# Rebalanced lookup counts, nine row slots, and top-MLP work regrouped into units with the last block split into two single-tile units

A Trainium2 kernel in raw Bass, reviewed for correctness before it was run.

## The reference

~~~python
import numpy as np
import jax
import jax.numpy as jnp
def _softmax(x, axis=-1):
    return jax.nn.softmax(x, axis=axis)
def _gelu(x):
    return jax.nn.gelu(x, approximate=True)
def _silu(x):
    return jax.nn.silu(x)
def _sigmoid(x):
    return jax.nn.sigmoid(x)
def _layernorm(x, axis=-1, eps=1e-05):
    m = jnp.mean(x, axis=axis, keepdims=True)
    v = jnp.var(x, axis=axis, keepdims=True)
    return (x - m) / jnp.sqrt(v + eps)
def _scatter_add(tgt, idx, src, axis=0):
    return tgt.at[idx].add(src)
def _segment_sum(src, seg, n):
    return jax.ops.segment_sum(src, seg, n)
kernel_name = 'mk_dlrm_tower_d1_rec_r8_f79c23'
def setup_inputs(seed: int=0):
    np.random.seed(seed)
    _w = jnp.asarray
    def _rec_inputs():
        import jax
        import jax.numpy as jnp
        _tk = jax.random.key(seed)
        ids = jnp.stack([jax.random.randint(jax.random.fold_in(_tk, 200 + f), (2048,), 0, v, jnp.int32) for f, v in enumerate([1000, 12500, 1000, 125000, 1250, 1000, 12500, 12500, 1000, 1250, 1250, 1000, 1000, 1250, 12500, 1000, 12500, 1000, 12500, 12500, 1000, 1000, 1250, 1000, 1250, 1000])], axis=1)
        tbl_0 = 0.05 * jax.random.normal(jax.random.fold_in(_tk, 500 + 0), (1000, 128), jnp.float32)
        tbl_1 = 0.05 * jax.random.normal(jax.random.fold_in(_tk, 500 + 1), (12500, 128), jnp.float32)
        tbl_2 = 0.05 * jax.random.normal(jax.random.fold_in(_tk, 500 + 2), (1000, 128), jnp.float32)
        tbl_3 = 0.05 * jax.random.normal(jax.random.fold_in(_tk, 500 + 3), (125000, 128), jnp.float32)
        tbl_4 = 0.05 * jax.random.normal(jax.random.fold_in(_tk, 500 + 4), (1250, 128), jnp.float32)
        tbl_5 = 0.05 * jax.random.normal(jax.random.fold_in(_tk, 500 + 5), (1000, 128), jnp.float32)
        tbl_6 = 0.05 * jax.random.normal(jax.random.fold_in(_tk, 500 + 6), (12500, 128), jnp.float32)
        tbl_7 = 0.05 * jax.random.normal(jax.random.fold_in(_tk, 500 + 7), (12500, 128), jnp.float32)
        tbl_8 = 0.05 * jax.random.normal(jax.random.fold_in(_tk, 500 + 8), (1000, 128), jnp.float32)
        tbl_9 = 0.05 * jax.random.normal(jax.random.fold_in(_tk, 500 + 9), (1250, 128), jnp.float32)
        tbl_10 = 0.05 * jax.random.normal(jax.random.fold_in(_tk, 500 + 10), (1250, 128), jnp.float32)
        tbl_11 = 0.05 * jax.random.normal(jax.random.fold_in(_tk, 500 + 11), (1000, 128), jnp.float32)
        tbl_12 = 0.05 * jax.random.normal(jax.random.fold_in(_tk, 500 + 12), (1000, 128), jnp.float32)
        tbl_13 = 0.05 * jax.random.normal(jax.random.fold_in(_tk, 500 + 13), (1250, 128), jnp.float32)
        tbl_14 = 0.05 * jax.random.normal(jax.random.fold_in(_tk, 500 + 14), (12500, 128), jnp.float32)
        tbl_15 = 0.05 * jax.random.normal(jax.random.fold_in(_tk, 500 + 15), (1000, 128), jnp.float32)
        tbl_16 = 0.05 * jax.random.normal(jax.random.fold_in(_tk, 500 + 16), (12500, 128), jnp.float32)
        tbl_17 = 0.05 * jax.random.normal(jax.random.fold_in(_tk, 500 + 17), (1000, 128), jnp.float32)
        tbl_18 = 0.05 * jax.random.normal(jax.random.fold_in(_tk, 500 + 18), (12500, 128), jnp.float32)
        tbl_19 = 0.05 * jax.random.normal(jax.random.fold_in(_tk, 500 + 19), (12500, 128), jnp.float32)
        tbl_20 = 0.05 * jax.random.normal(jax.random.fold_in(_tk, 500 + 20), (1000, 128), jnp.float32)
        tbl_21 = 0.05 * jax.random.normal(jax.random.fold_in(_tk, 500 + 21), (1000, 128), jnp.float32)
        tbl_22 = 0.05 * jax.random.normal(jax.random.fold_in(_tk, 500 + 22), (1250, 128), jnp.float32)
        tbl_23 = 0.05 * jax.random.normal(jax.random.fold_in(_tk, 500 + 23), (1000, 128), jnp.float32)
        tbl_24 = 0.05 * jax.random.normal(jax.random.fold_in(_tk, 500 + 24), (1250, 128), jnp.float32)
        tbl_25 = 0.05 * jax.random.normal(jax.random.fold_in(_tk, 500 + 25), (1000, 128), jnp.float32)
        _rk = jax.random.fold_in(_tk, 7)
        r_dense_features = -0.000520686 + 1.00062 * jax.random.normal(jax.random.fold_in(_rk, 101), (2048, 128), jnp.float32)
        W_top1 = 0.0405887 * jax.random.normal(jax.random.fold_in(_tk, 801), (607, 512), jnp.float32)
        W_top2 = 0.0441942 * jax.random.normal(jax.random.fold_in(_tk, 802), (512, 256), jnp.float32)
        W_top3 = 0.0625 * jax.random.normal(jax.random.fold_in(_tk, 803), (256, 1), jnp.float32)
        b_top1 = jnp.zeros((512,), jnp.float32)
        b_top2 = jnp.zeros((256,), jnp.float32)
        return (r_dense_features, ids, tbl_0, tbl_1, tbl_2, tbl_3, tbl_4, tbl_5, tbl_6, tbl_7, tbl_8, tbl_9, tbl_10, tbl_11, tbl_12, tbl_13, tbl_14, tbl_15, tbl_16, tbl_17, tbl_18, tbl_19, tbl_20, tbl_21, tbl_22, tbl_23, tbl_24, tbl_25, W_top1, b_top1, W_top2, b_top2, W_top3)
    r_dense_features, ids, tbl_0, tbl_1, tbl_2, tbl_3, tbl_4, tbl_5, tbl_6, tbl_7, tbl_8, tbl_9, tbl_10, tbl_11, tbl_12, tbl_13, tbl_14, tbl_15, tbl_16, tbl_17, tbl_18, tbl_19, tbl_20, tbl_21, tbl_22, tbl_23, tbl_24, tbl_25, W_top1, b_top1, W_top2, b_top2, W_top3 = _rec_inputs()
    def _L0_rec_setup():
        import jax, jax.numpy as jnp
        import numpy as np
        NUM_SPARSE = 26
        EMBED_DIM = 128
        BATCH = 2048
        key = jax.random.key(seed)
        k1, k2 = jax.random.split(key)
        dense_features = jax.random.normal(k1, (BATCH, EMBED_DIM), dtype=jnp.float32)
        sparse_features = jax.random.normal(k2, (BATCH, NUM_SPARSE, EMBED_DIM), dtype=jnp.float32)
        return {'dense_features': dense_features, 'sparse_features': sparse_features}
    _L0_rec_all = _L0_rec_setup()
    _L0_rec_in = {k: v for k, v in _L0_rec_all.items() if k in ()}
    del _L0_rec_all
    return {'r_dense_features': r_dense_features, 'ids': ids, 'tbl_0': tbl_0, 'tbl_1': tbl_1, 'tbl_2': tbl_2, 'tbl_3': tbl_3, 'tbl_4': tbl_4, 'tbl_5': tbl_5, 'tbl_6': tbl_6, 'tbl_7': tbl_7, 'tbl_8': tbl_8, 'tbl_9': tbl_9, 'tbl_10': tbl_10, 'tbl_11': tbl_11, 'tbl_12': tbl_12, 'tbl_13': tbl_13, 'tbl_14': tbl_14, 'tbl_15': tbl_15, 'tbl_16': tbl_16, 'tbl_17': tbl_17, 'tbl_18': tbl_18, 'tbl_19': tbl_19, 'tbl_20': tbl_20, 'tbl_21': tbl_21, 'tbl_22': tbl_22, 'tbl_23': tbl_23, 'tbl_24': tbl_24, 'tbl_25': tbl_25, 'W_top1': W_top1, 'b_top1': b_top1, 'W_top2': W_top2, 'b_top2': b_top2, 'W_top3': W_top3}
def reference(r_dense_features, ids, tbl_0, tbl_1, tbl_2, tbl_3, tbl_4, tbl_5, tbl_6, tbl_7, tbl_8, tbl_9, tbl_10, tbl_11, tbl_12, tbl_13, tbl_14, tbl_15, tbl_16, tbl_17, tbl_18, tbl_19, tbl_20, tbl_21, tbl_22, tbl_23, tbl_24, tbl_25, W_top1, b_top1, W_top2, b_top2, W_top3):
    import jax
    import jax.numpy as jnp
    def _L0_rec_ref(dense_features, sparse_features):
        import jax, jax.numpy as jnp
        import numpy as np
        NUM_SPARSE = 26
        EMBED_DIM = 128
        BATCH = 2048
        F = NUM_SPARSE + 1
        combined = jnp.concatenate([dense_features[:, None, :], sparse_features], axis=1)
        interactions = jnp.einsum('bfd,bgd->bfg', combined, combined)
        iu, ju = jnp.triu_indices(F, k=1)
        interactions_flat = interactions[:, iu, ju]
        return jnp.concatenate([dense_features, interactions_flat], axis=1)
    e = jnp.stack([tbl_0[ids[:, 0]], tbl_1[ids[:, 1]], tbl_2[ids[:, 2]], tbl_3[ids[:, 3]], tbl_4[ids[:, 4]], tbl_5[ids[:, 5]], tbl_6[ids[:, 6]], tbl_7[ids[:, 7]], tbl_8[ids[:, 8]], tbl_9[ids[:, 9]], tbl_10[ids[:, 10]], tbl_11[ids[:, 11]], tbl_12[ids[:, 12]], tbl_13[ids[:, 13]], tbl_14[ids[:, 14]], tbl_15[ids[:, 15]], tbl_16[ids[:, 16]], tbl_17[ids[:, 17]], tbl_18[ids[:, 18]], tbl_19[ids[:, 19]], tbl_20[ids[:, 20]], tbl_21[ids[:, 21]], tbl_22[ids[:, 22]], tbl_23[ids[:, 23]], tbl_24[ids[:, 24]], tbl_25[ids[:, 25]]], axis=1)
    z = _L0_rec_ref(r_dense_features, e)
    z = z.reshape(z.shape[0], -1)
    h = jnp.concatenate([z, r_dense_features], axis=1)
    h = jnp.maximum(h @ W_top1 + b_top1, 0.0)
    h = jnp.maximum(h @ W_top2 + b_top2, 0.0)
    y = h @ W_top3
    return y
_drawn_inputs = setup_inputs
def setup_inputs(seed=0):
    import zlib
    import numpy as np
    out = dict(_drawn_inputs(seed))
    spreads = {'b_top1': (0.0, 0.1), 'b_top2': (0.0, 0.1)}
    factors = {}
    for name, (base, spread) in spreads.items():
        noise = np.random.default_rng([zlib.crc32(name.encode()), seed]).standard_normal(out[name].shape)
        drawn = base * np.exp(spread * noise) if base else spread * noise
        out[name] = jnp.asarray(drawn.astype(out[name].dtype))
    for name, factor in factors.items():
        out[name] = (out[name] * factor).astype(out[name].dtype)
    return out
~~~

## The kernel before

This version passed the check below.

~~~python
import numpy as np
import concourse.bass as bass
from concourse import mybir
from contextlib import ExitStack
BATCH, DIM, TABLES = 2048, 128, 26
VOCAB = [1000, 12500, 1000, 125000, 1250, 1000, 12500, 12500, 1000, 1250, 1250, 1000, 1000, 1250,
         12500, 1000, 12500, 1000, 12500, 12500, 1000, 1000, 1250, 1000, 1250, 1000]
FEATURES = TABLES + 1
PAIRS = FEATURES * (FEATURES - 1) // 2
HIDDEN1, HIDDEN2 = 512, 256
BLOCK_LOOKUPS = [8, 11, 10, 10, 10, 9, 9, 9]
LOOKUPS, FEWEST = max(BLOCK_LOOKUPS), min(BLOCK_LOOKUPS)
LOOKED_UP = [t for t in range(TABLES) if VOCAB[t] == 1000][:LOOKUPS]
ORDER = [t + 1 for t in LOOKED_UP] + [t + 1 for t in range(TABLES) if t not in LOOKED_UP] + [0]
GATHERED = [f - 1 for f in ORDER[FEWEST:-1]]
SIDE = FEATURES - 1
BAND = 5
BLOCK = 256
def pair_list():
    pairs = []
    for r0 in range(0, SIDE - 1, BAND):
        pairs += [(r, s) for r in range(r0, r0 + BAND) for s in range(r0 + BAND - 1, SIDE)]
    pairs.append((SIDE - 1, SIDE - 1))
    for i in range(BAND - 1):
        pairs += [(r0 + i, s) for r0 in range(0, SIDE - 1, BAND) for s in range(r0 + i, r0 + BAND - 1)]
    return pairs
def pair_rows():
    rows = []
    for r, s in pair_list():
        a, b = sorted((ORDER[r], ORDER[s + 1]))
        rows.append(DIM + a * FEATURES - a * (a + 1) // 2 + (b - a - 1))
    assert len(set(rows)) == PAIRS
    return rows
def dlrm_tower(nc, dense, ids_gathered, ids_looked_up, tables, w1_dense, w1_pairs, b1, w2, b2, w3, out):
    fp32, fp32r = mybir.dt.float32, mybir.dt.float32r
    i32, i16, u32 = mybir.dt.int32, mybir.dt.int16, mybir.dt.uint32
    ALU, ACT = mybir.AluOpType, mybir.ActivationFunctionType
    TILE = 128
    TILES = BATCH // TILE
    BLOCKS = BATCH // BLOCK
    def grouped(features):
        n = -(-len(features) // 4)
        return [features[len(features) * e // n:len(features) * (e + 1) // n] for e in range(n)]
    GROUP = [grouped(list(range(BLOCK_LOOKUPS[t * TILE // BLOCK], FEATURES))) for t in range(TILES)]
    GROUP_USES = [(t, e) for t in range(TILES) for e in range(len(GROUP[t]))]
    GROUP_NO = {use: n for n, use in enumerate(GROUP_USES)}
    ROW_SLOTS = 7
    CHUNKS = 8
    HALF = 16
    KCH = [128, 128, PAIRS - 256, DIM]
    N1, N2 = HIDDEN1 // 128, HIDDEN2 // 128
    HOTS = 8
    RAW, LIDS = 6, 4
    LOOKS = [(b, i) for b in range(BLOCKS) for i in range(BLOCK_LOOKUPS[b])]
    timed = []
    def at(time, *step):
        timed.append((time, len(timed), step))
    def look_time(k, h):
        b, i = LOOKS[k]
        return b - 1 + (i + h / 2) / BLOCK_LOOKUPS[b] + (0.02 if b else 0.0)
    def embed_time(t, e):
        return ((-0.35, 0.15, 0.65, 1.05, 1.6, 2.05)[t] if t < 6 else t / 2 - 0.6) + 0.24 * e / len(GROUP[t])
    for i in range(LOOKUPS):
        at(-1.6 + 0.1 * i if i >= RAW else -2.0 + i / 100, "load", i)
        at((-1.5, -1.3)[i] if i < 2 else -1.1 + 0.1 * i, "split", i)
    at(-0.55, "weights_load")
    for k in range(len(LOOKS)):
        at(look_time(k - LIDS, 1) + 0.002 if k >= LIDS else -1.995 + k / 100, "lids", k)
        for h in range(2):
            at(look_time(k - 1, h) + 0.001 if k >= 1 else -1.4 + h / 50, "hots", k, h)
            at(look_time(k, h), "look", k, h)
    for t in range(TILES):
        for e in range(len(GROUP[t])):
            at(embed_time(t, e), "embed", t, e)
        before = GROUP_NO[t, len(GROUP[t]) - 1] - ROW_SLOTS
        at(embed_time(*GROUP_USES[before]) + 0.001 if before >= 0 else -1.9, "drow", t)
        for n in (2 * t, 2 * t + 1):
            at(t // 2 + 0.03 + 0.33 * (t % 2) + 0.13 * (n % 2), "gram", n)
        at(t // 2 + 0.25 + 0.33 * (t % 2), "pairs", t)
    for j in range(6):
        at(0.2 + 0.06 * j, "weights", j)
    for u in range(BLOCKS):
        for c in range(2):
            at(u + 0.67 + 0.02 * c, "z", u, c)
        for n in range(N1):
            at(u + 0.75 + 0.08 * n, "l1", u, n)
        for n in range(N2):
            at(u + 1.09 + 0.07 * n, "l2", u, n)
        at(u + 1.26, "l3", u)
    STEPS = [step for _, _, step in sorted(timed)]
    def pair_of_looks(k):
        first = k - LOOKS[k][1] % 2
        return first, min(first + 1, k - LOOKS[k][1] + len([1 for b, _ in LOOKS if b == LOOKS[k][0]]) - 1)
    emb_bank_of, emb_before = {}, {}
    last_step = [None] * 3
    through = [-3, -2, -1]
    for now, s in enumerate(STEPS):
        if s[0] == "embed" or (s[0] == "look" and s[2] == 0 and pair_of_looks(s[1])[0] == s[1]):
            i = through.index(min(through))
            assert through[i] < now
            emb_bank_of[s], emb_before[s] = i, last_step[i]
            last_step[i] = s if s[0] == "embed" else ("look", pair_of_looks(s[1])[1], 1)
            through[i] = STEPS.index(last_step[i])
    mlp_uses = [s for s in STEPS if s[0] in ("z", "l1", "l2", "l3")]
    mlp_use = {s: i for i, s in enumerate(mlp_uses)}
    placed = {s: i + 1 for i, s in enumerate(s for s in STEPS if s[0] == "embed" or (
        s[0] == "look" and s[2] == 1 and pair_of_looks(s[1])[1] == s[1]))}
    over_raw = [s for s in placed if s[1] >= (BLOCK_LOOKUPS[0] if s[0] == "look" else 2)][0]
    ctx = ExitStack()
    with ctx:
        def sb(name, shape, dt=fp32):
            return ctx.enter_context(nc.sbuf_tensor(name, shape, dt))
        def sem(name):
            return ctx.enter_context(nc.semaphore(name))
        def banks(name, n):
            return [ctx.enter_context(nc.psum_tensor(f"{name}{i}", [128, 512], fp32)) for i in range(n)]
        ident = sb("ident", [128, 128])
        emb_at = nc.sbuf_base
        emb = sb("emb", [128, 2 * BLOCK, FEATURES])
        raw = nc.alloc_sbuf_tensor_at("raw", [128, RAW, CHUNKS * DIM], fp32, offset=emb_at + BLOCK * FEATURES * 4)
        room_at = nc.sbuf_base
        room = sb("room", [128, 2 * (N1 + 3) * BLOCK])
        h1h = nc.alloc_sbuf_tensor_at("h1h", [128, N1, BLOCK], fp32r, offset=room_at)
        h1l = nc.alloc_sbuf_tensor_at("h1l", [128, N1, BLOCK], fp32r, offset=room_at + N1 * BLOCK * 4)
        zh_at = room_at + 2 * N1 * BLOCK * 4
        zh = nc.alloc_sbuf_tensor_at("zh", [128, 3, BLOCK], fp32r, offset=zh_at)
        zl = nc.alloc_sbuf_tensor_at("zl", [128, 3, BLOCK], fp32r, offset=zh_at + 3 * BLOCK * 4)
        h2 = nc.alloc_sbuf_tensor_at("h2", [128, N2, BLOCK], fp32, offset=zh_at)
        w1_stage = nc.alloc_sbuf_tensor_at("w1_stage", [128, 5, HIDDEN1], fp32, offset=room_at)
        w2_stage = nc.alloc_sbuf_tensor_at("w2_stage", [128, N1, HIDDEN2], fp32, offset=room_at + 5 * HIDDEN1 * 4)
        rows = sb("rows", [128, ROW_SLOTS, 4, DIM])
        table_hl = sb("table_hl", [128, LOOKUPS, 2, CHUNKS * DIM], fp32r)
        hot = sb("hot", [128, HOTS, BLOCK], fp32r)
        lids = sb("lids", [128, LIDS, BLOCK], i16)
        dense_h = sb("dense_h", [128, 2, BLOCK], fp32r)
        dense_l = sb("dense_l", [128, 2, BLOCK], fp32r)
        w1h = sb("w1h", [128, 4, HIDDEN1], fp32r)
        w1l = sb("w1l", [128, 4, HIDDEN1], fp32r)
        w2h = sb("w2h", [128, N1, HIDDEN2], fp32r)
        w2l = sb("w2l", [128, N1, HIDDEN2], fp32r)
        pairs = sb("pairs", [128, 2, PAIRS])
        gram_sb = sb("gram_sb", [128, SIDE, 32])
        turned = sb("turned", [128, SIDE, 32])
        gather_ids = sb("gather_ids", [128, TILES, len(GATHERED)], i32)
        w3_sb = sb("w3_sb", [128, N2])
        b1_sb = sb("b1_sb", [128, N1])
        b2_sb = sb("b2_sb", [128, N2])
        row_number = sb("row_number", [128, CHUNKS])
        row_number_i = sb("row_number_i", [128, CHUNKS], i32)
        y_rows = sb("y_rows", [128, TILE])
        emb_ps = banks("emb_ps", 3)
        mix_ps = banks("mix_ps", 2)
        mlp_ps = banks("mlp_ps", 3)
        first_ids_in, ids_in = sem("first_ids_in"), sem("ids_in")
        rows_in = [sem(f"rows_in{s}") for s in range(ROW_SLOTS)]
        dense_in = [sem(f"dense_in{s}") for s in range(2)]
        raw_in = [sem(f"raw_in{s}") for s in range(RAW)]
        lids_in = [sem(f"lids_in{s}") for s in range(LIDS)]
        weights_in = sem("weights_in")
        y_out = sem("y_out")
        zeroed, const_ready = sem("zeroed"), sem("const_ready")
        hot_used = sem("hot_used")
        embeds_done = sem("embeds_done")
        grams_done = sem("grams_done")
        mlp_full = sem("mlp_full")
        table_high = sem("table_high")
        emb_placed = sem("emb_placed")
        gram_out = sem("gram_out")
        pairs_done = sem("pairs_done")
        z_high = sem("z_high")
        h1_high = sem("h1_high")
        h2_ready = sem("h2_ready")
        y_ready = sem("y_ready")
        w_high = sem("w_high")
        stage_zeroed, w1_sum = sem("stage_zeroed"), sem("w1_sum")
        mix_zeroed = sem("mix_zeroed")
        table_low = sem("table_low")
        hot_ready = sem("hot_ready")
        turn_done = sem("turn_done")
        dense_low = sem("dense_low")
        z_low = sem("z_low")
        h1_low = sem("h1_low")
        w_low = sem("w_low")
        block = ctx.enter_context(nc.Block())
        def wait(engine, semaphore, count):
            if count > 0:
                engine.wait_ge(semaphore, count)
        def run(parts):
            for what, *n in STEPS:
                if what in parts:
                    parts[what](*n)
        def emb_bank(use):
            return emb_ps[emb_bank_of[use]]
        def mlp_bank(use):
            return mlp_ps[mlp_use[use] % 3]
        def wait_emb_bank(engine, use):
            before = emb_before[use]
            if before is not None:
                what, n, e = before
                if what == "embed" and e == len(GROUP[n]) - 1:
                    engine.wait_ge(dense_low, n + 1)
                else:
                    engine.wait_ge(emb_placed, placed[before])
        def wait_mlp_bank(engine, use):
            if mlp_use[use] >= 3:
                what, u, *n = mlp_uses[mlp_use[use] - 3]
                if what == "z":
                    engine.wait_ge(z_low, 2 * u + n[0] + 1)
                elif what == "l1":
                    engine.wait_ge(h1_low, N1 * u + n[0] + 1)
                elif what == "l2":
                    engine.wait_ge(h2_ready, N2 * u + n[0] + 1)
                else:
                    engine.wait_ge(y_ready, u + 1)
        def samples(t):
            return slice(t % 4 * TILE, t % 4 * TILE + TILE)
        def dense_part(dense_x, t):
            return dense_x[:, t // 2 % 2, t % 2 * TILE:t % 2 * TILE + TILE]
        def z_part(z_x, bank, c):
            if c == 0:
                return z_x[:, 0:2, :], bank[:, :].rearrange("p (c s) -> p c s", c=2)
            return z_x[0:KCH[2], 2, :], bank[0:KCH[2], 0:BLOCK]
        @block.sync
        def _(sp):
            def load(i):
                wait(sp, table_low, i - RAW + 1)
                sp.dma_start(raw[:, i % RAW, :], tables[LOOKED_UP[i]].rearrange("(p c) d -> p (c d)", c=CHUNKS)) \
                    .then_inc(raw_in[i % RAW], 16)
                if i == 2:
                    sp.dma_start(gather_ids[:, 1:TILES, :], ids_gathered[:, 1:TILES, :]).then_inc(ids_in, 16)
            def load_lids(k):
                wait(sp, hot_ready, CHUNKS * (k - LIDS + 1))
                b, i = LOOKS[k]
                sp.dma_start(lids[:, k % LIDS, :],
                             ids_looked_up[i:i + 1, b * BLOCK:(b + 1) * BLOCK].to_broadcast([128, BLOCK])) \
                    .then_inc(lids_in[k % LIDS], 16)
            def drow(t):
                use = GROUP_NO[t, len(GROUP[t]) - 1]
                wait(sp, embeds_done, use - ROW_SLOTS + 1)
                sp.dma_start(rows[:, use % ROW_SLOTS, len(GROUP[t][-1]) - 1, :], dense[t * TILE:(t + 1) * TILE, :]) \
                    .then_inc(dense_in[t % 2], 16)
            def weights_load():
                sp.dma_start(w1_stage[:, 0, :], w1_pairs[0:128, :]).then_inc(weights_in, 16)
                sp.dma_start(w1_stage[:, 1, :], w1_pairs[128:256, :]).then_inc(weights_in, 16)
                sp.wait_ge(stage_zeroed, 1)
                sp.dma_start(w1_stage[0:KCH[2], 2, :], w1_pairs[256:PAIRS, :]).then_inc(weights_in, 16)
                sp.dma_start(w1_stage[:, 3, :], w1_dense[0:DIM, :]).then_inc(weights_in, 16)
                sp.dma_start(w1_stage[:, 4, :], w1_dense[DIM:2 * DIM, :]).then_inc(weights_in, 16)
                sp.dma_start(w2_stage[:, :, :], w2.rearrange("(c p) n -> p c n", p=128)).then_inc(weights_in, 16)
                sp.dma_start(w3_sb[:, :], w3).then_inc(weights_in, 16)
                sp.dma_start(b1_sb[:, :], b1).then_inc(weights_in, 16)
                sp.dma_start(b2_sb[:, :], b2).then_inc(weights_in, 16)
            sp.dma_start(gather_ids[:, 0, :], ids_gathered[:, 0, :]).then_inc(first_ids_in, 16)
            run({"load": load, "lids": load_lids, "drow": drow, "weights_load": weights_load})
        @block.gpsimd
        def _(pool):
            pool.memset(ident[:, :], 0.0).then_inc(zeroed, 1)
            pool.iota(row_number_i[:, :], pattern=[[1, CHUNKS]], base=0, channel_multiplier=CHUNKS) \
                .then_inc(zeroed, 1)
            pool.wait_ge(zeroed, 2)
            pool.affine_select(out=ident[:, :], in_=ident[:, :], compare_op=ALU.not_equal, fill=1.0,
                               base=0, pattern=[[-1, 128]], channel_multiplier=1).then_inc(const_ready, 1)
            pool.tensor_copy(row_number[:, :], row_number_i[:, :]).then_inc(const_ready, 1)
            pool.wait_ge(first_ids_in, 16)
            for t in range(TILES):
                if t == 1:
                    pool.wait_ge(ids_in, 16)
                for e, group in enumerate(GROUP[t]):
                    use = GROUP_NO[t, e]
                    wait(pool, embeds_done, use - ROW_SLOTS + 1)
                    for q, f in enumerate(group):
                        if f < FEATURES - 1:
                            g = f - FEWEST
                            pool.indirect_dma_start(
                                out=rows[:, use % ROW_SLOTS, q, :], out_offset=None, in_=tables[GATHERED[g]],
                                in_offset=bass.IndirectOffsetOnAxis(ap=gather_ids[:, t, g:g + 1], axis=0),
                            ).then_inc(rows_in[use % ROW_SLOTS], 16)
        def rows_landed(use):
            return 16 * sum(len([f for f in GROUP[t][e] if f < FEATURES - 1])
                            for t, e in GROUP_USES[use % ROW_SLOTS:use + 1:ROW_SLOTS])
        @block.tensor
        def _(pe):
            def look(k, h):
                first, _ = pair_of_looks(k)
                use, i = ("look", first, 0), LOOKS[k][1]
                bank = emb_bank(use)[:, BLOCK * (k - first):BLOCK * (k - first) + BLOCK]
                if h == 0:
                    if k == first:
                        wait_emb_bank(pe, use)
                    if k < BLOCK_LOOKUPS[0]:
                        pe.wait_ge(table_low, k + 1)
                    elif k == BLOCK_LOOKUPS[0]:
                        pe.wait_ge(table_low, LOOKUPS)
                for c in range(h * CHUNKS // 2, (h + 1) * CHUNKS // 2):
                    n = k * CHUNKS + c
                    pe.wait_ge(hot_ready, n + 1)
                    cols = slice(DIM * c, DIM * c + DIM)
                    pe.matmul(bank, table_hl[:, i, 0, cols], hot[:, n % HOTS, :], start=(c == 0), stop=False)
                    pe.matmul(bank, table_hl[:, i, 1, cols], hot[:, n % HOTS, :],
                              start=False, stop=(c == CHUNKS - 1)).then_inc(hot_used, 1)
            def embed(t, e):
                use, n = ("embed", t, e), GROUP_NO[t, e]
                pe.wait_ge(rows_in[n % ROW_SLOTS], rows_landed(n))
                if e == len(GROUP[t]) - 1:
                    pe.wait_ge(dense_in[t % 2], 16 * (t // 2 + 1))
                wait_emb_bank(pe, use)
                for q in range(len(GROUP[t][e])):
                    last = pe.transpose(emb_bank(use)[:, 128 * q:128 * q + 128], rows[:, n % ROW_SLOTS, q, :], ident[:, :])
                last.then_inc(embeds_done, 1)
            def gram(n):
                t, side = n // 2, n % 2
                bank = mix_ps[n % 2]
                if side == 0:
                    b = t // 2
                    pe.wait_ge(emb_placed, max(
                        [placed["look", pair_of_looks(k)[1], 1] for k in range(len(LOOKS)) if LOOKS[k][0] == b] +
                        [placed["embed", t, e] for e in range(len(GROUP[t]))]))
                wait(pe, gram_out, n - 1)
                for q in range(HALF):
                    for j in range(4):
                        s = t % 4 * TILE + 32 * j + HALF * side + q
                        last = pe.matmul(bank[32 * j:32 * j + SIDE, SIDE * q:SIDE * q + SIDE],
                                         emb[:, s, 1:FEATURES], emb[:, s, 0:SIDE], start=True, stop=True)
                last.then_inc(grams_done, 1)
            def z(u, c):
                use = ("z", u, c)
                if c == 0:
                    pe.wait_ge(pairs_done, 2 * u + 2)
                wait_mlp_bank(pe, use)
                for d in ((0, 1), (2,))[c]:
                    for t in range(2):
                        at_col = BLOCK * (d % 2) + TILE * t
                        last = pe.transpose(mlp_bank(use)[0:KCH[d], at_col:at_col + TILE],
                                            pairs[:, t, 128 * d:128 * d + KCH[d]], ident[:, :])
                last.then_inc(mlp_full, 1)
            def l1(u, n):
                use = ("l1", u, n)
                bank, cols = mlp_bank(use)[:, 0:BLOCK], slice(128 * n, 128 * n + 128)
                if u == 0 and n == 0:
                    pe.wait_ge(w_low, 6)
                wait_mlp_bank(pe, use)
                for c in (3, 0, 1, 2):
                    if c == 3:
                        high, low = dense_h[:, u % 2, :], dense_l[:, u % 2, :]
                        pe.wait_ge(dense_low, 2 * u + 2)
                    else:
                        high, low = zh[0:KCH[c], c, :], zl[0:KCH[c], c, :]
                        pe.wait_ge(z_low, 2 * u + c // 2 + 1)
                    k = KCH[c]
                    pe.matmul(bank, w1h[0:k, c, cols], high, start=(c == 3), stop=False)
                    pe.matmul(bank, w1l[0:k, c, cols], high, start=False, stop=False)
                    last = pe.matmul(bank, w1h[0:k, c, cols], low, start=False, stop=(c == 2))
                last.then_inc(mlp_full, 1)
            def l2(u, n):
                use = ("l2", u, n)
                bank, cols = mlp_bank(use)[:, 0:BLOCK], slice(128 * n, 128 * n + 128)
                wait_mlp_bank(pe, use)
                for c in range(N1):
                    pe.wait_ge(h1_low, N1 * u + c + 1)
                    pe.matmul(bank, w2h[:, c, cols], h1h[:, c, :], start=(c == 0), stop=False)
                    pe.matmul(bank, w2l[:, c, cols], h1h[:, c, :], start=False, stop=False)
                    last = pe.matmul(bank, w2h[:, c, cols], h1l[:, c, :], start=False, stop=(c == N1 - 1))
                last.then_inc(mlp_full, 1)
            def l3(u):
                use = ("l3", u)
                wait_mlp_bank(pe, use)
                pe.wait_ge(h2_ready, N2 * (u + 1))
                for c in range(N2):
                    for t in range(2):
                        last = pe.matmul(mlp_bank(use)[32 * t:32 * t + 1, 0:TILE], w3_sb[:, c:c + 1],
                                         h2[:, c, TILE * t:TILE * t + TILE], start=(c == 0), stop=(c == N2 - 1))
                last.then_inc(mlp_full, 1)
            pe.wait_ge(const_ready, 2)
            pe.wait_ge(mix_zeroed, 2)
            run({"look": look, "embed": embed, "gram": gram, "z": z, "l1": l1, "l2": l2, "l3": l3})
        @block.scalar
        def _(act):
            def split(i):
                act.wait_ge(raw_in[i % RAW], 16 * (i // RAW + 1))
                act.activation(table_hl[:, i, 0, :], raw[:, i % RAW, :], ACT.Copy).then_inc(table_high, 1)
            def place(step, to, bank):
                if step == over_raw:
                    act.wait_ge(table_low, LOOKUPS)
                act.activation(to, bank, ACT.Copy).then_inc(emb_placed, 1)
            def look(k, h):
                first, last = pair_of_looks(k)
                if h == 0 or k < last:
                    return
                n, i, half = last - first + 1, LOOKS[first][1], LOOKS[k][0] % 2 * BLOCK
                act.wait_ge(hot_used, CHUNKS * (k + 1))
                place(("look", k, 1), emb[:, half:half + BLOCK, i:i + n],
                      emb_bank(("look", first, 0))[:, 0:BLOCK * n].rearrange("p (k s) -> p s k", k=n))
            def embed(t, e):
                use = ("embed", t, e)
                bank, n, first = emb_bank(use), len(GROUP[t][e]), GROUP[t][e][0]
                act.wait_ge(embeds_done, GROUP_NO[t, e] + 1)
                if e == len(GROUP[t]) - 1:
                    act.activation(dense_part(dense_h, t), bank[:, 128 * n - 128:128 * n], ACT.Copy)
                place(use, emb[:, samples(t), first:first + n],
                      bank[:, 0:128 * n].rearrange("p (k s) -> p s k", k=n))
            def gram(n):
                t, side = n // 2, n % 2
                act.wait_ge(grams_done, n + 1)
                if side == 0:
                    wait(act, turn_done, t)
                act.activation(gram_sb[:, :, HALF * side:HALF * side + HALF].rearrange("p r q -> p q r"),
                               mix_ps[n % 2][:, 0:SIDE * HALF].rearrange("p (q r) -> p q r", r=SIDE), ACT.Copy) \
                    .then_inc(gram_out, 1)
            def pair_copies(t):
                act.wait_ge(turn_done, t + 1)
                if t >= 2:
                    act.wait_ge(mlp_full, mlp_use["z", t // 2 - 1, 1] + 1)
                col = 0
                for r0 in range(0, SIDE - 1, BAND):
                    wide = SIDE - (r0 + BAND - 1)
                    act.activation(pairs[:, t % 2, col:col + BAND * wide].rearrange("p (r s) -> p r s", r=BAND),
                                   turned[:, r0:r0 + BAND, r0 + BAND - 1:SIDE], ACT.Copy)
                    col += BAND * wide
                act.activation(pairs[:, t % 2, col:col + 1], turned[:, SIDE - 1, SIDE - 1:SIDE], ACT.Copy)
                col += 1
                for i in range(BAND - 1):
                    wide = BAND - 1 - i
                    last = act.activation(
                        pairs[:, t % 2, col:col + BAND * wide].rearrange("p (k s) -> p k s", k=BAND),
                        bass.AP(turned, 33 * i, [[SIDE * 32, 128], [33 * BAND, BAND], [1, wide]]), ACT.Copy)
                    col += BAND * wide
                assert col == PAIRS
                last.then_inc(pairs_done, 1)
            def z(u, c):
                act.wait_ge(mlp_full, mlp_use["z", u, c] + 1)
                if u == 0 and c == 0:
                    act.wait_ge(w_low, 6)
                high, bank = z_part(zh, mlp_bank(("z", u, c)), c)
                act.activation(high, bank, ACT.Copy).then_inc(z_high, 1)
            def l1(u, n):
                bank = mlp_bank(("l1", u, n))[:, 0:BLOCK]
                act.wait_ge(mlp_full, mlp_use["l1", u, n] + 1)
                act.activation(h1h[:, n, :], bank, ACT.Relu, bias=b1_sb[:, n:n + 1])
                act.activation(bank, bank, ACT.Relu, bias=b1_sb[:, n:n + 1]).then_inc(h1_high, 1)
            def l2(u, n):
                use = ("l2", u, n)
                act.wait_ge(mlp_full, mlp_use[use] + 1)
                act.activation(h2[:, n, :], mlp_bank(use)[:, 0:BLOCK], ACT.Relu,
                               bias=b2_sb[:, n:n + 1]).then_inc(h2_ready, 1)
            def l3(u):
                use = ("l3", u)
                act.wait_ge(mlp_full, mlp_use[use] + 1)
                wait(act, y_out, 16 * u)
                act.activation(y_rows[:, :], mlp_bank(use)[:, 0:TILE], ACT.Copy).then_inc(y_ready, 1)
                act.wait_ge(y_ready, u + 1)
                act.dma_start(out[u * BLOCK:(u + 1) * BLOCK, :].rearrange("(t s) o -> t (s o)", t=2),
                              y_rows[0:64:32, :]).then_inc(y_out, 16)
            def weights(j):
                act.wait_ge(weights_in, 16 * 9)
                if j == 3:
                    act.wait_ge(w1_sum, 1)
                if j < 4:
                    act.activation(w1h[:, j, :], w1_stage[:, j, :], ACT.Copy).then_inc(w_high, 1)
                else:
                    half = slice(2 * (j - 4), 2 * (j - 4) + 2)
                    act.activation(w2h[:, half, :], w2_stage[:, half, :], ACT.Copy).then_inc(w_high, 1)
            run({"split": split, "look": look, "embed": embed, "gram": gram, "pairs": pair_copies, "z": z,
                 "l1": l1, "l2": l2, "l3": l3, "weights": weights})
            act.wait_ge(y_out, 16 * BLOCKS)
        @block.vector
        def _(dve):
            def split(i):
                dve.wait_ge(table_high, i + 1)
                dve.tensor_tensor(table_hl[:, i, 1, :], raw[:, i % RAW, :], table_hl[:, i, 0, :].bitcast(fp32),
                                  ALU.subtract).then_inc(table_low, 1)
            def hots(k, h):
                if h == 0:
                    dve.wait_ge(lids_in[k % LIDS], 16 * (k // LIDS + 1))
                for c in range(h * CHUNKS // 2, (h + 1) * CHUNKS // 2):
                    n = k * CHUNKS + c
                    wait(dve, hot_used, n - HOTS + 1)
                    dve.tensor_scalar(hot[:, n % HOTS, :], lids[:, k % LIDS, :],
                                      row_number[:, c:c + 1], None, ALU.is_equal).then_inc(hot_ready, 1)
            def embed(t, e):
                if e < len(GROUP[t]) - 1:
                    return
                use, n = ("embed", t, e), len(GROUP[t][e])
                dve.wait_ge(emb_placed, placed[use])
                dve.tensor_tensor(dense_part(dense_l, t), emb_bank(use)[:, 128 * n - 128:128 * n],
                                  dense_part(dense_h, t).bitcast(fp32), ALU.subtract).then_inc(dense_low, 1)
            def gram(n):
                if n % 2 == 0:
                    return
                t = n // 2
                dve.wait_ge(gram_out, n + 1)
                wait(dve, pairs_done, t)
                dve.transpose(turned[:, :, :].bitcast(u32), gram_sb[:, :, :].bitcast(u32)).then_inc(turn_done, 1)
            def z(u, c):
                dve.wait_ge(z_high, 2 * u + c + 1)
                low, bank = z_part(zl, mlp_bank(("z", u, c)), c)
                dve.tensor_tensor(low, bank, z_part(zh, mlp_bank(("z", u, c)), c)[0].bitcast(fp32), ALU.subtract) \
                    .then_inc(z_low, 1)
            def l1(u, n):
                dve.wait_ge(h1_high, N1 * u + n + 1)
                dve.tensor_tensor(h1l[:, n, :], mlp_bank(("l1", u, n))[:, 0:BLOCK], h1h[:, n, :].bitcast(fp32),
                                  ALU.subtract).then_inc(h1_low, 1)
            def weights(j):
                if j == 0:
                    dve.wait_ge(weights_in, 16 * 9)
                    dve.tensor_tensor(w1_stage[:, 3, :], w1_stage[:, 3, :], w1_stage[:, 4, :], ALU.add) \
                        .then_inc(w1_sum, 1)
                dve.wait_ge(w_high, j + 1)
                if j < 4:
                    dve.tensor_tensor(w1l[:, j, :], w1_stage[:, j, :], w1h[:, j, :].bitcast(fp32), ALU.subtract) \
                        .then_inc(w_low, 1)
                else:
                    half = slice(2 * (j - 4), 2 * (j - 4) + 2)
                    dve.tensor_tensor(w2l[:, half, :], w2_stage[:, half, :], w2h[:, half, :].bitcast(fp32),
                                      ALU.subtract).then_inc(w_low, 1)
            dve.memset(w1_stage[:, 2, :], 0.0).then_inc(stage_zeroed, 1)
            for bank in mix_ps:
                dve.memset(bank[:, :], 0.0).then_inc(mix_zeroed, 1)
            dve.wait_ge(const_ready, 2)
            run({"split": split, "hots": hots, "embed": embed, "gram": gram, "z": z, "l1": l1, "weights": weights})
def kernel(**inputs):
    import concourse.bacc as bacc
    from concourse.bass_utils import run_bass_kernel_spmd
    ids = np.asarray(inputs["ids"])
    w1 = np.asarray(inputs["W_top1"])
    low_ids = np.ascontiguousarray(ids[:, LOOKED_UP].T).view(np.int16)[:, 0::2]
    arrays = {
        "dense": np.ascontiguousarray(inputs["r_dense_features"]),
        "ids_gathered": np.ascontiguousarray(ids[:, GATHERED].reshape(-1, 128, len(GATHERED)).transpose(1, 0, 2)),
        "ids_looked_up": np.ascontiguousarray(low_ids),
        "w1_dense": np.ascontiguousarray(np.concatenate([w1[:DIM], w1[DIM + PAIRS:]])),
        "w1_pairs": np.ascontiguousarray(w1[pair_rows()]),
        "b1": np.ascontiguousarray(np.asarray(inputs["b_top1"]).reshape(-1, 128).T),
        "w2": np.ascontiguousarray(inputs["W_top2"]),
        "b2": np.ascontiguousarray(np.asarray(inputs["b_top2"]).reshape(-1, 128).T),
        "w3": np.ascontiguousarray(np.asarray(inputs["W_top3"]).reshape(-1, 128).T),
    }
    for t in range(TABLES):
        table = np.asarray(inputs[f"tbl_{t}"])
        fill = 1024 - VOCAB[t] if t in LOOKED_UP else 0
        arrays[f"table{t}"] = np.ascontiguousarray(np.pad(table, ((0, fill), (0, 0))))
    nc = bacc.Bacc("TRN2", target_bir_lowering=False, num_devices=1, dynamic_dma_scratch_size=4096)
    ap = {name: nc.dram_tensor(name, a.shape, mybir.dt.from_np(a.dtype), kind="ExternalInput").ap()
          for name, a in arrays.items()}
    out = nc.dram_tensor("y", (BATCH, 1), mybir.dt.float32, kind="ExternalOutput").ap()
    dlrm_tower(nc, ap["dense"], ap["ids_gathered"], ap["ids_looked_up"],
               [ap[f"table{t}"] for t in range(TABLES)], ap["w1_dense"], ap["w1_pairs"],
               ap["b1"], ap["w2"], ap["b2"], ap["w3"], out)
    return run_bass_kernel_spmd(nc, [arrays], core_ids=[0]).results[0]["y"]
~~~

## The change

The change evens out how many embedding features each 256-sample block takes from the on-chip one-hot lookup, so at most ten tables stay in SBUF. Part of the freed space goes to nine gather slots instead of seven. The top MLP now runs over `UNITS`: seven two-tile units, then tiles 14 and 15 alone. The first half of the last block can therefore start its MLP while the second half is still forming its pairs, to shorten the tail.

~~~diff
--- before.py
+++ after.py
@@ -7,9 +7,9 @@
          12500, 1000, 12500, 1000, 12500, 12500, 1000, 1000, 1250, 1000, 1250, 1000]
 FEATURES = TABLES + 1
 PAIRS = FEATURES * (FEATURES - 1) // 2
 HIDDEN1, HIDDEN2 = 512, 256
-BLOCK_LOOKUPS = [8, 11, 10, 10, 10, 9, 9, 9]
+BLOCK_LOOKUPS = [10, 10, 10, 10, 9, 9, 9, 9]
 LOOKUPS, FEWEST = max(BLOCK_LOOKUPS), min(BLOCK_LOOKUPS)
 LOOKED_UP = [t for t in range(TABLES) if VOCAB[t] == 1000][:LOOKUPS]
 ORDER = [t + 1 for t in LOOKED_UP] + [t + 1 for t in range(TABLES) if t not in LOOKED_UP] + [0]
 GATHERED = [f - 1 for f in ORDER[FEWEST:-1]]
@@ -37,15 +37,17 @@
     ALU, ACT = mybir.AluOpType, mybir.ActivationFunctionType
     TILE = 128
     TILES = BATCH // TILE
     BLOCKS = BATCH // BLOCK
+    UNITS = [(t, 2) for t in range(0, TILES - 2, 2)] + [(TILES - 2, 1), (TILES - 1, 1)]
+    UNIT_OF = {t + i: u for u, (t, n) in enumerate(UNITS) for i in range(n)}
     def grouped(features):
         n = -(-len(features) // 4)
         return [features[len(features) * e // n:len(features) * (e + 1) // n] for e in range(n)]
     GROUP = [grouped(list(range(BLOCK_LOOKUPS[t * TILE // BLOCK], FEATURES))) for t in range(TILES)]
     GROUP_USES = [(t, e) for t in range(TILES) for e in range(len(GROUP[t]))]
     GROUP_NO = {use: n for n, use in enumerate(GROUP_USES)}
-    ROW_SLOTS = 7
+    ROW_SLOTS = 9
     CHUNKS = 8
     HALF = 16
     KCH = [128, 128, PAIRS - 256, DIM]
     N1, N2 = HIDDEN1 // 128, HIDDEN2 // 128
@@ -78,16 +80,17 @@
             at(t // 2 + 0.03 + 0.33 * (t % 2) + 0.13 * (n % 2), "gram", n)
         at(t // 2 + 0.25 + 0.33 * (t % 2), "pairs", t)
     for j in range(6):
         at(0.2 + 0.06 * j, "weights", j)
-    for u in range(BLOCKS):
+    for u, (t, count) in enumerate(UNITS):
+        begin = t // 2 + (0.67 if count == 2 else 0.46 + 0.3 * (t % 2))
         for c in range(2):
-            at(u + 0.67 + 0.02 * c, "z", u, c)
+            at(begin + 0.02 * c, "z", u, c)
         for n in range(N1):
-            at(u + 0.75 + 0.08 * n, "l1", u, n)
+            at(begin + 0.08 + 0.08 * n, "l1", u, n)
         for n in range(N2):
-            at(u + 1.09 + 0.07 * n, "l2", u, n)
-        at(u + 1.26, "l3", u)
+            at(begin + 0.42 + 0.07 * n, "l2", u, n)
+        at(begin + 0.59, "l3", u)
     STEPS = [step for _, _, step in sorted(timed)]
     def pair_of_looks(k):
         first = k - LOOKS[k][1] % 2
         return first, min(first + 1, k - LOOKS[k][1] + len([1 for b, _ in LOOKS if b == LOOKS[k][0]]) - 1)
@@ -215,12 +218,19 @@
         def samples(t):
             return slice(t % 4 * TILE, t % 4 * TILE + TILE)
         def dense_part(dense_x, t):
             return dense_x[:, t // 2 % 2, t % 2 * TILE:t % 2 * TILE + TILE]
-        def z_part(z_x, bank, c):
+        def wide(u):
+            return TILE * UNITS[u][1]
+        def own(u):
+            t, count = UNITS[u]
+            return slice(t % 2 * TILE, t % 2 * TILE + TILE * count)
+        def dense_of(dense_x, u):
+            return dense_x[:, UNITS[u][0] // 2 % 2, own(u)]
+        def z_part(z_x, bank, u, c):
             if c == 0:
-                return z_x[:, 0:2, :], bank[:, :].rearrange("p (c s) -> p c s", c=2)
-            return z_x[0:KCH[2], 2, :], bank[0:KCH[2], 0:BLOCK]
+                return z_x[:, 0:2, own(u)], bank[:, :].rearrange("p (c s) -> p c s", c=2)[:, :, 0:wide(u)]
+            return z_x[0:KCH[2], 2, own(u)], bank[0:KCH[2], 0:wide(u)]
         @block.sync
         def _(sp):
             def load(i):
                 wait(sp, table_low, i - RAW + 1)
@@ -324,52 +334,52 @@
                 last.then_inc(grams_done, 1)
             def z(u, c):
                 use = ("z", u, c)
                 if c == 0:
-                    pe.wait_ge(pairs_done, 2 * u + 2)
+                    pe.wait_ge(pairs_done, sum(UNITS[u]))
                 wait_mlp_bank(pe, use)
                 for d in ((0, 1), (2,))[c]:
-                    for t in range(2):
+                    for t in range(UNITS[u][1]):
                         at_col = BLOCK * (d % 2) + TILE * t
                         last = pe.transpose(mlp_bank(use)[0:KCH[d], at_col:at_col + TILE],
-                                            pairs[:, t, 128 * d:128 * d + KCH[d]], ident[:, :])
+                                            pairs[:, (UNITS[u][0] + t) % 2, 128 * d:128 * d + KCH[d]], ident[:, :])
                 last.then_inc(mlp_full, 1)
             def l1(u, n):
                 use = ("l1", u, n)
-                bank, cols = mlp_bank(use)[:, 0:BLOCK], slice(128 * n, 128 * n + 128)
+                bank, cols = mlp_bank(use)[:, 0:wide(u)], slice(128 * n, 128 * n + 128)
                 if u == 0 and n == 0:
                     pe.wait_ge(w_low, 6)
                 wait_mlp_bank(pe, use)
                 for c in (3, 0, 1, 2):
                     if c == 3:
-                        high, low = dense_h[:, u % 2, :], dense_l[:, u % 2, :]
-                        pe.wait_ge(dense_low, 2 * u + 2)
+                        high, low = dense_of(dense_h, u), dense_of(dense_l, u)
+                        pe.wait_ge(dense_low, sum(UNITS[u]))
                     else:
-                        high, low = zh[0:KCH[c], c, :], zl[0:KCH[c], c, :]
+                        high, low = zh[0:KCH[c], c, own(u)], zl[0:KCH[c], c, own(u)]
                         pe.wait_ge(z_low, 2 * u + c // 2 + 1)
                     k = KCH[c]
                     pe.matmul(bank, w1h[0:k, c, cols], high, start=(c == 3), stop=False)
                     pe.matmul(bank, w1l[0:k, c, cols], high, start=False, stop=False)
                     last = pe.matmul(bank, w1h[0:k, c, cols], low, start=False, stop=(c == 2))
                 last.then_inc(mlp_full, 1)
             def l2(u, n):
                 use = ("l2", u, n)
-                bank, cols = mlp_bank(use)[:, 0:BLOCK], slice(128 * n, 128 * n + 128)
+                bank, cols = mlp_bank(use)[:, 0:wide(u)], slice(128 * n, 128 * n + 128)
                 wait_mlp_bank(pe, use)
                 for c in range(N1):
                     pe.wait_ge(h1_low, N1 * u + c + 1)
-                    pe.matmul(bank, w2h[:, c, cols], h1h[:, c, :], start=(c == 0), stop=False)
-                    pe.matmul(bank, w2l[:, c, cols], h1h[:, c, :], start=False, stop=False)
-                    last = pe.matmul(bank, w2h[:, c, cols], h1l[:, c, :], start=False, stop=(c == N1 - 1))
+                    pe.matmul(bank, w2h[:, c, cols], h1h[:, c, own(u)], start=(c == 0), stop=False)
+                    pe.matmul(bank, w2l[:, c, cols], h1h[:, c, own(u)], start=False, stop=False)
+                    last = pe.matmul(bank, w2h[:, c, cols], h1l[:, c, own(u)], start=False, stop=(c == N1 - 1))
                 last.then_inc(mlp_full, 1)
             def l3(u):
                 use = ("l3", u)
                 wait_mlp_bank(pe, use)
                 pe.wait_ge(h2_ready, N2 * (u + 1))
                 for c in range(N2):
-                    for t in range(2):
+                    for t in range(UNITS[u][1]):
                         last = pe.matmul(mlp_bank(use)[32 * t:32 * t + 1, 0:TILE], w3_sb[:, c:c + 1],
-                                         h2[:, c, TILE * t:TILE * t + TILE], start=(c == 0), stop=(c == N2 - 1))
+                                         h2[:, c, own(u)][:, TILE * t:TILE * t + TILE], start=(c == 0), stop=(c == N2 - 1))
                 last.then_inc(mlp_full, 1)
             pe.wait_ge(const_ready, 2)
             pe.wait_ge(mix_zeroed, 2)
             run({"look": look, "embed": embed, "gram": gram, "z": z, "l1": l1, "l2": l2, "l3": l3})
@@ -408,9 +418,9 @@
                     .then_inc(gram_out, 1)
             def pair_copies(t):
                 act.wait_ge(turn_done, t + 1)
                 if t >= 2:
-                    act.wait_ge(mlp_full, mlp_use["z", t // 2 - 1, 1] + 1)
+                    act.wait_ge(mlp_full, mlp_use["z", UNIT_OF[t - 2], 1] + 1)
                 col = 0
                 for r0 in range(0, SIDE - 1, BAND):
                     wide = SIDE - (r0 + BAND - 1)
                     act.activation(pairs[:, t % 2, col:col + BAND * wide].rearrange("p (r s) -> p r s", r=BAND),
@@ -429,28 +439,29 @@
             def z(u, c):
                 act.wait_ge(mlp_full, mlp_use["z", u, c] + 1)
                 if u == 0 and c == 0:
                     act.wait_ge(w_low, 6)
-                high, bank = z_part(zh, mlp_bank(("z", u, c)), c)
+                high, bank = z_part(zh, mlp_bank(("z", u, c)), u, c)
                 act.activation(high, bank, ACT.Copy).then_inc(z_high, 1)
             def l1(u, n):
-                bank = mlp_bank(("l1", u, n))[:, 0:BLOCK]
+                bank = mlp_bank(("l1", u, n))[:, 0:wide(u)]
                 act.wait_ge(mlp_full, mlp_use["l1", u, n] + 1)
-                act.activation(h1h[:, n, :], bank, ACT.Relu, bias=b1_sb[:, n:n + 1])
+                act.activation(h1h[:, n, own(u)], bank, ACT.Relu, bias=b1_sb[:, n:n + 1])
                 act.activation(bank, bank, ACT.Relu, bias=b1_sb[:, n:n + 1]).then_inc(h1_high, 1)
             def l2(u, n):
                 use = ("l2", u, n)
                 act.wait_ge(mlp_full, mlp_use[use] + 1)
-                act.activation(h2[:, n, :], mlp_bank(use)[:, 0:BLOCK], ACT.Relu,
+                act.activation(h2[:, n, own(u)], mlp_bank(use)[:, 0:wide(u)], ACT.Relu,
                                bias=b2_sb[:, n:n + 1]).then_inc(h2_ready, 1)
             def l3(u):
                 use = ("l3", u)
                 act.wait_ge(mlp_full, mlp_use[use] + 1)
                 wait(act, y_out, 16 * u)
                 act.activation(y_rows[:, :], mlp_bank(use)[:, 0:TILE], ACT.Copy).then_inc(y_ready, 1)
                 act.wait_ge(y_ready, u + 1)
-                act.dma_start(out[u * BLOCK:(u + 1) * BLOCK, :].rearrange("(t s) o -> t (s o)", t=2),
-                              y_rows[0:64:32, :]).then_inc(y_out, 16)
+                first, count = UNITS[u]
+                act.dma_start(out[first * TILE:(first + count) * TILE, :].rearrange("(t s) o -> t (s o)", t=count),
+                              y_rows[0:32 * count:32, :]).then_inc(y_out, 16)
             def weights(j):
                 act.wait_ge(weights_in, 16 * 9)
                 if j == 3:
                     act.wait_ge(w1_sum, 1)
@@ -460,9 +471,9 @@
                     half = slice(2 * (j - 4), 2 * (j - 4) + 2)
                     act.activation(w2h[:, half, :], w2_stage[:, half, :], ACT.Copy).then_inc(w_high, 1)
             run({"split": split, "look": look, "embed": embed, "gram": gram, "pairs": pair_copies, "z": z,
                  "l1": l1, "l2": l2, "l3": l3, "weights": weights})
-            act.wait_ge(y_out, 16 * BLOCKS)
+            act.wait_ge(y_out, 16 * len(UNITS))
         @block.vector
         def _(dve):
             def split(i):
                 dve.wait_ge(table_high, i + 1)
@@ -491,14 +502,14 @@
                 wait(dve, pairs_done, t)
                 dve.transpose(turned[:, :, :].bitcast(u32), gram_sb[:, :, :].bitcast(u32)).then_inc(turn_done, 1)
             def z(u, c):
                 dve.wait_ge(z_high, 2 * u + c + 1)
-                low, bank = z_part(zl, mlp_bank(("z", u, c)), c)
-                dve.tensor_tensor(low, bank, z_part(zh, mlp_bank(("z", u, c)), c)[0].bitcast(fp32), ALU.subtract) \
+                low, bank = z_part(zl, mlp_bank(("z", u, c)), u, c)
+                dve.tensor_tensor(low, bank, z_part(zh, mlp_bank(("z", u, c)), u, c)[0].bitcast(fp32), ALU.subtract) \
                     .then_inc(z_low, 1)
             def l1(u, n):
                 dve.wait_ge(h1_high, N1 * u + n + 1)
-                dve.tensor_tensor(h1l[:, n, :], mlp_bank(("l1", u, n))[:, 0:BLOCK], h1h[:, n, :].bitcast(fp32),
+                dve.tensor_tensor(h1l[:, n, own(u)], mlp_bank(("l1", u, n))[:, 0:wide(u)], h1h[:, n, own(u)].bitcast(fp32),
                                   ALU.subtract).then_inc(h1_low, 1)
             def weights(j):
                 if j == 0:
                     dve.wait_ge(weights_in, 16 * 9)
~~~

## The check

The check is the build for the chip, then a run in the instruction-level simulator with its race detector on. The run must end, and the outputs must be finite and agree with the reference within bounds. The ways it can end:

A. it passes
B. a data race: two accesses to the same memory (SBUF, PSUM or DRAM) that nothing orders, a PSUM bank conflict among them
C. a semaphore race: a wait that different increments can meet, or an increment or clear that is not ordered with a wait and can change what the wait sees
D. deadlock or hang: instructions wait on each other for ever, whether the build finds the cycle, the simulator stops, or the run times out
E. NaN or inf turns up in an output or on the way
F. wrong values: finite, but they differ from the reference by more than the check allows
G. a read of memory that was never written or still holds another tile's data, or an access out of bounds
H. the build refuses the kernel: no space, an operand or instruction that the hardware rules do not allow, or a check of the builder such as low-precision accumulation
I. the chip stops the program with an error

## The review, before the run

**Overlap of units 7 and 8 (least trusted place).** Unit 7 begins at 7.46 and unit 8 at 7.76. The order is `z(8,0)` 7.76, `z(8,1)` and `l1(7,3)` about 7.78, `l1(8,0)` 7.84, `l2(7,0)` 7.88, `l1(8,1)` 7.92, up to `l3(7)` 8.05. Two units now live in `zh`, `zl`, `h1h`, `h1l` and `h2` at once.
- `own(7)` is 0:128 and `own(8)` is 128:256, so their bytes are disjoint in all five buffers.
- `h2` aliases the first two chunks of `zh` with the same 256-column pitch. `h2[:, n, own(7)]` therefore covers only unit 7's `zh`, last read by `l1(7,3)`. The ScalarE write waits for `mlp_full` of `l2(7,n)`, which PE issues later.
- Both units overwrite columns of `h2` from unit 6. Those were read by `l3(6)` at 7.26, before either `z` on PE, and ScalarE waits on that `z`.
- The strided write `zh[:, 0:2, 128:256]` is unordered with PE's read of `zh[:, c, 0:128]` in `l1(7,3)`. This is safe by exact bytes; only a detector using bounding ranges would object.

**Counting semaphores.** `z_high`, `z_low`, `h1_high`, `h1_low`, `h2_ready` and `y_ready` use formulas in `u`, so each kind of step must run in `(u, n)` order. `l1(7,3)` 7.78 precedes `l1(8,0)` 7.84, `l2(7,1)` 7.95 precedes `l2(8,0)` 8.18, and `l3(7)` precedes `l3(8)`. `mlp_full` and the bank rotation use the global `mlp_use`, so a near-tie at 7.78 is consistent on every engine.

**MLP banks.** Each use waits for the final reader of the use three earlier, always an earlier step. `l3` copies 128 partitions of columns 0:128. Earlier `l1` outputs filled all of these, even when a one-tile unit writes one row.

**Pairs and dense.** `sum(UNITS[u])` gives 2u+2, then 15 and 16. `pairs(14)` 7.25 precedes `z(7)`, and `pairs(15)` 7.58 precedes `z(8)`. Reuse waits on `UNIT_OF[t - 2]`; for tiles 14 and 15 that is unit 6, which read tiles 12 and 13. `dense_of` selects slot 1, columns 0:128 and 128:256, matching `dense_part`.

**Row slots.** Every tile has 17 or 18 non-looked-up features, hence five groups of at most four and 80 uses. `drow(t)` waits for `embeds_done` 5t−4 and is placed just after `embed(t-1,0)`, which supplies it. `drow(t+2)` waits for 5t+6, past the 5t+5 that marks tile t consumed, so `dense_in[t%2]` never has two loads in flight. `rows_landed` follows the same stride of nine.

**Lookups.** Ten tables are split by -0.2. `split(i)` leads `look(i,0)` by at least 0.1, and load 9 at -0.7 follows split 3 at -0.8. The first write over `raw` is the block 1 look pair at 0.17, and it waits for `table_low` 10. `FEWEST` is 9 and `GATHERED` has 17 entries, so `g` runs 0..16. Embeds of tile 1 end at 0.342, before its gram at 0.36.

**Embedding banks.** Only one look pair is open at a time, so three banks satisfy `assert through[i] < now`.

**Shapes and scope.** A one-tile `z` writes bank columns 0:128 and 256:384, which `z_part` reads. The output slice `y_rows[0:32:32, :]` is one row against a `[1, 128]` destination. The local `wide` in `pair_copies` shadows the helper only there. `y_out` ends at 16·9.

**Space.** `table_hl` loses 8192 bytes per partition and `rows` gains 4096. The total is about 220.6 KB plus 4 KB of scratch, below 224 KiB. More gathers can be in flight against that scratch, but none waits on a later one.

**Numerics.** The kinds of arithmetic are unchanged. The fp32r matmuls of the last units stream 128 columns, and nothing seen forbids that.

Chances: A 0.86, B 0.05, C 0.01, D 0.02, E 0.01, F 0.02, G 0.01, H 0.02, I 0.00.

Forecast: A

## The result

The version passed the check. It also gave the right result on a Trainium2 chip.

## Which parts matter

Each of these was run through the same check:

- the change without its part at lines 360 to 412 (from `pe.matmul(bank, w2h[:, c, cols], h1h[:, c, :], start=(c == 0), stop=Fa`) of the kernel before: was refused by the build ("AssertionError: matmul output free dimension mismatch: expected 256 (rhs free dimension), but got 128 /   line 291, in dlrm_tower: @block.tensor /   line 385, in _: run({"look": look, "embed": embed, "gram": gram, "z": z, "l1": l1, "l2": l2, "l3": l3})")

## Why

The version passes because each place where two units can overlap is kept apart by columns, or by program order together with semaphores. The waits on `pairs_done` and `dense_low`, which used the block number to count tiles, now use the tile count.

**Columns.** `UNITS` is seven pairs, then `(14, 1)` and `(15, 1)`. By the step times, `z(8,0)` at 7.76 precedes `l1(7,3)` at about 7.78. ScalarE may therefore write unit 8's `zh` while TensorE still reads unit 7's. The line that keeps them apart is `return slice(t % 2 * TILE, t % 2 * TILE + TILE * count)`, which gives 0:128 for unit 7 and 128:256 for unit 8. Had unit 8 used columns from 0, nothing would order ScalarE's write of `zh` against `l1(7,3)` reading it: a race (not run).

**The alias of `h2` on `zh`.** Both start at `zh_at` with a pitch of 256 columns, so `h2[:, n, own(u)]` covers only the same unit's columns. ScalarE waits there with `act.wait_ge(mlp_full, mlp_use[use] + 1)`. TensorE raises that count in `l2(u,n)`, after all of `l1(u,·)`. The old `h2` of unit 6 is last read by `l3(6)` at 7.26, before `z(7,0)` at 7.46.

**Counts by tile.** `pe.wait_ge(pairs_done, sum(UNITS[u]))` gives 2u+2 for the seven pairs, then 15 and 16. The old `2 * u + 2` would ask for 16 at unit 7. On TensorE, `z(7,0)` at 7.46 stands before `gram(31)` at 7.49, and the sixteenth `pairs_done` needs `gram(31)`. TensorE would be waiting for its own later step: a hang (not run). `dense_low` is counted the same way.

**Order of the other counts.** Waits such as `N1 * u + n + 1` need each kind of step in unit order. `l1(7,3)` at 7.78 precedes `l1(8,0)` at 7.84, `l2(7,1)` at 7.95 precedes `l2(8,0)` at 8.18, and `l3(7)` precedes `l3(8)`. The bank rotation uses `mlp_use`, taken from the one list that TensorE, ScalarE and VectorE all follow.

**Widths.** This is the only part that a further run tests. Without the edits at lines 360 to 412, the build stops with "matmul output free dimension mismatch: expected 256 (rhs free dimension), but got 128". The output was already cut to `wide(u)` while `h1h[:, c, :]` stayed 256 wide. That group also holds the `l3` slices and the reuse wait in `pair_copies`. The failed build stops before `l3` of units 7 and 8 and before the ScalarE block, so it tests neither. The `l3` slice matters: with columns from 0, unit 8 would read unit 7's `h2` and give wrong values (not run). The wait does not change in number: for tiles 2 to 15, `UNIT_OF[t - 2]` equals `t // 2 - 1`.

**Slots and space.** Each tile has 17 or 18 features outside the lookup, so five groups and 80 uses. From t = 1 on, `drow(t)` waits for `embeds_done` 5t−4, which `embed(t-1,0)` supplies just before it. By count, SBUF use is 220,568 bytes plus 4,096 of scratch, against 229,376. With eleven tables and nine slots it would be about 8 KB more and would not fit (not run).

**Not settled.** No run tests the column choice, the tile counts, the slot count or the lookup counts alone. Whether the change saves time is not shown.

## On a chip

The version also gave the right result on a Trainium2 chip, so nothing that a simulator pass leaves open went wrong there. The Trainium skill's page "PSUM — Partial Sum Buffer" says two engines on one bank and quadrant at the same time raise an error and can corrupt data, and the semaphores in the code are what keep them apart. How often the chip run was repeated, and with what timing, is not shown.

## The review in hindsight

The review forecast A and was right. The deciding step was to treat units 7 and 8 as live together. It took the step times, found "`own(7)` is 0:128 and `own(8)` is 128:256, so their bytes are disjoint in all five buffers", and then checked the alias of `h2` on `zh` separately. It also replaced the unit formulas by numbers: "`sum(UNITS[u])` gives 2u+2, then 15 and 16."

Its main stated doubt was that "only a detector using bounding ranges would object" to the strided `zh` write. The pass closes that doubt for this detector. Its space total of 220.6 KB plus 4 KB agrees with a recount, and no real flaw was found. It did not remark that the rewritten wait in `pair_copies` yields the same numbers as before, which would have removed that line from the list of risks.

## What to carry to other kernels

When a loop's unit of work is split so that two units overlap, list every buffer both touch and write out the exact columns of each, aliases included. That is a check for SBUF; in PSUM two engines collide on one bank and quadrant even at disjoint columns, so check the semaphores there. Recompute every wait that used the loop index as a stand-in for finished tiles, with the real numbers of the last trips. Narrow the output and the moving operand of each matmul together: the builder refused such a width mismatch in the run with a part left out. Check the column offsets separately, since that run shows nothing about slices of equal width at the wrong columns.
